# A change to a kernel

A Trainium2 kernel in raw Bass. Each change is traced through the code before it is run; then its result is given, and at the end why.

## The inputs

From the reference program:

~~~python
kernel_name = 'mk_flamingo_gated_d2_seqx_r8_9b69f9'
~~~

The reference program's inputs, by name, type and shape:

~~~text
x: float32 [32, 64, 128]
ctx_1024: float32 [32, 64, 128]
g_xattn: float32 [2]
g_ffn: float32 [2]
L0_xattn_Wq: float32 [128, 128]
L0_xattn_bq: float32 [128]
L0_xattn_Wk: float32 [128, 128]
L0_xattn_bk: float32 [128]
L0_xattn_Wv: float32 [128, 128]
L0_xattn_bv: float32 [128]
L0_xattn_Wo: float32 [128, 128]
L0_xattn_bo: float32 [128]
L0_ffn_Wr: float32 [128, 8]
L0_ffn_W1: float32 [8, 128, 512]
L0_ffn_b1: float32 [8, 512]
L0_ffn_W2: float32 [8, 512, 128]
L0_ffn_b2: float32 [8, 128]
L1_xattn_Wq: float32 [128, 128]
L1_xattn_bq: float32 [128]
L1_xattn_Wk: float32 [128, 128]
L1_xattn_bk: float32 [128]
L1_xattn_Wv: float32 [128, 128]
L1_xattn_bv: float32 [128]
L1_xattn_Wo: float32 [128, 128]
L1_xattn_bo: float32 [128]
L1_ffn_w_gate: float32 [352, 128]
L1_ffn_w_up: float32 [352, 128]
L1_ffn_w_down: float32 [128, 352]
~~~

## The kernel

This version passes the check below. Parts that the changes do not touch are left out, as marked.

~~~python
from contextlib import ExitStack
import numpy as np
import concourse.bass as bass
from concourse import mybir
F32 = mybir.dt.float32
I32 = mybir.dt.int32
ALU = mybir.AluOpType
ACT = mybir.ActivationFunctionType
AX = mybir.AxisListType.X
P = 128
B, S, D = 32, 64, 128
TILES = B * S // P
# ... lines 13 to 16 left out
MT = 3
# ... lines 18 to 20 left out
G4 = TILES // 4
PAIRS = TILES // 2
RPT = 2
MOE_TILES = (B * TOPK + E * (RPT - 1)) // RPT
SLOTS = RPT * MOE_TILES
# ... lines 26 to 30 left out
ROWS = B + SPARE
# ... lines 32 to 53 left out
class Steps:
# ... lines 55 to 58 left out
    def did(self, ins):
        ins.then_inc(self.sem, 1)
        self.n += 1
        return ins
# ... lines 63 to 69 left out
    def step(self, ins):
        self.did(ins)
        self.settle()
def build(nc, a):
    with ExitStack() as ctx:
        def sb(name, cols, dt=F32):
            return ctx.enter_context(nc.sbuf_tensor("s_" + name, [P] + list(cols), dt))
        x = sb("x", [TILES, D])
        xn = sb("xn", [TILES, D])
        xt = sb("xt", [ROWS * S])
        ctxS = sb("ctxT", [ROWS * S])
        ctxN = sb("ctxN", [TILES, D])
# ... lines 82 to 88 stand in the diff
                return v
            names = "abcdef"[:len(shape)]
            return v.rearrange(f"p ({' '.join(names)}) -> p {' '.join(names)}", **dict(zip(names, shape)))
        def carve(start, *shape):
            return shaped(region[:, start:start + int(np.prod(shape))], shape)
        taken = [0]
        def sm(*shape):
            lo = taken[0]
            taken[0] += int(np.prod(shape))
            return shaped(small[:, lo:taken[0]], shape)
        def pc(name, parts=P):
            lo, hi = COL[name]
            return par[0:parts, lo:hi]
# ... lines 102 to 104 left out
        acc = shaped(ctxS[:], (ROWS, S))
# ... lines 106 to 126 left out
        wguT, wdT = carve(24320, 2 * MT * P), carve(25088, MT, D)
# ... lines 128 to 136 left out
        y1 = carve(27904, 4, P)
# ... lines 138 to 140 left out
        hT = [carve(7040 + 2 * MT * P * i, 2, MT, P) for i in range(2)]
        stats, mv, ve, rstd = sm(TILES, 6), sm(TILES, 2), sm(TILES), sm(TILES)
        negmean, shift, spare = sm(TILES), sm(TILES), sm(1)
        tg, b64 = sm(4), sm(3, 8)
        mx = [sm(H) for _ in range(2)]
        pooled, lg, lmax, lidx, lidf = sm(B), sm(E), sm(8), sm(8).bitcast(mybir.dt.uint32), sm(2)
        ld, le, lw = sm(1), sm(1), sm(2)
        ls = sm(1)
        oh, mem, wt, wtT = sm(2, E), sm(E), sm(E), sm(B)
        tcol, tend, base2, rank = sm(NCOL), sm(MOE_TILES), sm(E), sm(E)
        slot_t, slot_k, ohs, ohb, ohw = sm(2, E), sm(2), sm(2, SLOTS), sm(SLOTS), sm(SLOTS)
# ... lines 152 to 170 stand in the diff
        xn_d xv_done xm_done xd_done xq_done xqt_done xqt_used gate_done gu_done sg_done hh_done hv_done hm_done hd_done hq_done ht_done ht_used dn_done x4_done out_done dve_d""".split()
        m = {n: ctx.enter_context(nc.semaphore(n)) for n in names}
        x_sem, ctx_sem = [m["ld_x0"], m["ld_x1"]], [m["ld_ctx0"], m["ld_ctx1"]]
        w_sem = [m[f"w{i}"] for i in range(6)]
        block = ctx.enter_context(nc.Block())
        scale = float(HD) ** -0.5
        ln = {"pool": 0}
        def ln_stats(dve, st, g0, g1):
            for t in range(g0, g1):
                st.did(dve.bn_stats(stats[:, t, :], x[:, t, :]))
            st.settle()
            for t in range(g0, g1):
                st.did(dve.bn_aggr(mv[:, t, :], stats[:, t, :]))
            st.settle()
            dve.tensor_scalar(negmean[:, g0:g1], mv[:, g0:g1, 0], -1.0, None, ALU.mult).then_inc(m["ve_ready"], 1)
            dve.tensor_scalar(ve[:, g0:g1], mv[:, g0:g1, 1], EPS, None, ALU.add).then_inc(m["ve_ready"], 1)
        def normalise(eng, g0, g1, done, nth):
            eng.wait_ge(m["rstd_ready"], nth)
            for t in range(g0, g1):
                if eng is nc.scalar:
                    ins = eng.activation(xn[:, t, :], x[:, t, :], ACT.Identity, bias=shift[:, t:t + 1], scale=rstd[:, t:t + 1])
                else:
                    ins = eng.tensor_scalar(xn[:, t, :], x[:, t, :], rstd[:, t:t + 1], shift[:, t:t + 1], ALU.mult, ALU.add)
                ins.then_inc(done, 1)
        def powers(pool, g0, g1):
            ln["pool"] += 1
            pool.wait_ge(m["ve_ready"], 2 * ln["pool"])
            pool.tensor_tensor(rstd[:, g0:g1], ve[:, g0:g1], pc("half")[:, g0:g1], ALU.pow).then_inc(m["pow_done"], 1)
            pool.wait_ge(m["pow_done"], ln["pool"])
            pool.tensor_tensor(shift[:, g0:g1], negmean[:, g0:g1], rstd[:, g0:g1], ALU.mult).then_inc(m["rstd_ready"], 1)
# ... lines 201 to 219 left out
        def _(sp):
# ... lines 221 to 242 left out
            for q in range(PAIRS):
                sp.wait_ge(m["x4_done"], q + 1)
                sp.dma_start(out[q], x[:, 2 * q:2 * q + 2, :]).then_inc(m["out_done"], 16)
            sp.wait_ge(m["out_done"], 16 * PAIRS)
        @block.gpsimd
        def _(pool):
# ... lines 249 to 253 left out
            pool.memset(acc[:, B:ROWS, :], 0.0).then_inc(m["spare_zero"], 1)
            def bias_rows():
                pool.wait_ge(m["ld_rest"], 16)
                pool.tensor_copy(bvrep, pc("bv_col")[:, H:H + 1].broadcast_to([P, P])).then_inc(m["bias_rows"], 1)
                pool.tensor_copy(borow, pc("ident")[:, H:H + 1].broadcast_to([P, P])).then_inc(m["bias_rows"], 1)
            def head_blocks(g):
# ... lines 260 to 262 left out
                for j in range(8):
                    pool.tensor_scalar(kbd[g % 2][:, j, :], cols, hmask[:, j:j + 1], None, ALU.mult).then_inc(m["kbd_done"], 1)
            pool.wait_ge(m["hmask_ready"], 2)
            for r in range(2 * G4):
# ... lines 267 to 270 left out
                dst = (kT if r < G4 else qT)[:, 8 * (r % G4):8 * (r % G4) + 8, :]
                pool.tensor_tensor(dst, rt[r % 2][0], rt[r % 2][1], ALU.add).then_inc(m["rope_sum"], 1)
                if r == 3:
                    bias_rows()
            def bias_added(g):
                pool.wait_ge(m["xn_a_late" if g >= 2 else "xn_a"], 4 * (g % 2) + 4)
                pool.wait_ge(m["bias_ready"], 1)
                pool.tensor_tensor(x[:, 4 * g:4 * g + 4, :], x[:, 4 * g:4 * g + 4, :],
                                   bout.unsqueeze(1).broadcast_to([P, 4, D]), ALU.add).then_inc(m["x_biased"], 1)
# ... lines 280 to 289 left out
            pool.wait_ge(m["tr2_used"], G4)
# ... lines 291 to 302 left out
            pool.wait_ge(m["wsc_ready"], 1)
            pool.tensor_tensor(blocks(wv), blocks(wnat), spread(win, NB_W), ALU.mult).then_inc(m["wv_ready"], 1)
            gather(6, 7)
            pool.wait_ge(m["wabs_ready"], 1)
            pool.tensor_tensor(blocks(wm), blocks(wm), spread(win, NB_W), ALU.mult).then_inc(m["wm_ready"], 1)
            gather(7, 8)
            pool.wait_ge(m["wm_ready"], 1)
            pool.tensor_scalar(wm, wm, FINE, 1.5, ALU.mult, ALU.max).then_inc(m["wm_ready"], 1)
            gather(8, 10)
            pool.wait_ge(m["wv_ready"], 1)
            pool.wait_ge(m["wm_ready"], 2)
            pool.tensor_tensor(wd_, wm, wv, ALU.subtract).then_inc(m["wm_ready"], 1)
            gather(10, 11)
            pool.wait_ge(m["wm_ready"], 3)
            pool.tensor_tensor(wd_, wm, wd_, ALU.subtract).then_inc(m["wm_ready"], 1)
            gather(11, 12)
            pool.wait_ge(m["wm_ready"], 4)
            fp4_unscale(pool, wd_, wsc, NB_W, wv).then_inc(m["wq_ready"], 1)
# ... lines 321 to 326 stand in the diff
                pool.tensor_tensor(of1[:, 2 * q:2 * q + 2, :], of1[:, 2 * q:2 * q + 2, :], of2[:, 2 * q:2 * q + 2, :],
                                   ALU.add).then_inc(m["of_ready"], 1)
            def x_unscale(g):
                pool.wait_ge(m["xd_done"], g + 1)
                fp4_unscale(pool, qd[g % 2], xsc[g % 2], 4 * D // BLK, qv[g % 2]).then_inc(m["xq_done"], 1)
# ... lines 332 to 352 left out
        def _(act):
# ... lines 354 to 359 left out
            act.activation(tg, pc("gate"), ACT.Tanh).then_inc(m["gates"], 1)
            def values_kept(r):
                act.wait_ge(m["v_done"], r + 1)
                for half in range(2):
                    rows = slice(S * half, S * half + S)
                    src = ps[rows, 4 + r % 2, :].rearrange("p (b c h d) -> p b c h d", b=4, c=8, h=2)[:, :, :, half, :]
                    lo = (HD + 1) * half
                    act.copy(vbd[rows, 4 * r:4 * r + 4, :, lo:lo + HD], src).then_inc(m["v_used"], 1)
            def x_transposed(g):
                act.wait_ge(m["tr1"], g + 1)
                act.copy(xt[:, 512 * g:512 * g + 512], ps[:, 6 + g % 2, :]).then_inc(m["tr1_used"], 1)
# ... lines 371 to 377 left out
            def second_blocks(first):
# ... lines 379 to 381 left out
                for j in range(first, first + 4):
                    act.activation(kbd[1][:, j, :], cols, ACT.Identity, scale=hmask[:, j:j + 1]).then_inc(m["kbd_second"], 1)
# ... lines 384 to 391 left out
            def exponent(t):
                act.wait_ge(m["s_sub"], t + 1)
                act.activation(pr[t % 2], ssub[t % 2].rearrange("p h s -> p (h s)"), ACT.Exp, scale=scale).then_inc(m["exp_done"], 1)
# ... lines 395 to 399 left out
            def output_turned(t):
                act.wait_ge(m["at_done"], t + 1)
                act.copy(anT[t % 2], ps[:, 6 + t % 2, 2 * P:3 * P]).then_inc(m["at_copied"], 1)
            def context_turned(g):
                act.wait_ge(m["cf_done"], g + 1)
                act.copy(ctxF[:, 512 * g:512 * g + 512], ps[:, CTX_BANK[g], :]).then_inc(m["cf_used"], 1)
            def tokens_turned(g):
                act.wait_ge(m["tr2"], g + 1)
                act.copy(xt[:, 512 * g:512 * g + 512], ps[:, g, :]).then_inc(m["tr2_used"], 1)
            def kv_turned(n):
                act.wait_ge(m["kv_done"], n + 1)
                z, bank = (kf, 6 + n % 2) if n < G4 else (vf, 2 + n % 2)
                act.copy(z[:, 8 * (n % G4):8 * (n % G4) + 8].rearrange("p b c s -> p (b c s)"), ps[:, bank, :]).then_inc(m["kv_used"], 1)
# ... lines 413 to 436 left out
            act.copy(acc[:, 0:B, :], ps[:, 2, 0:B].unsqueeze(2).broadcast_to([P, B, S])).then_inc(m["acc_ready"], 1)
            kv_turned(1)
            def gelu(j):
                act.wait_ge(m["h_done"], j + 1)
                for c in range(FC):
                    ins = act.activation(hg[j % 3][:, c, :], ps[:, j % 3, RPT * S * c:RPT * S * (c + 1)], ACT.Gelu,
                                         bias=wbuf[j % 6][:, FF + FC * D + c:FF + FC * D + c + 1])
                ins.then_inc(m["hg_done"], 1)
            preload(ACT.Gelu)
            for j in range(MOE_TILES):
                gelu(j)
                if j == 6:
                    act.wait_ge(m["ld_ffn"], 16)
                    act.activation(wm, wnat, ACT.Abs).then_inc(m["wabs_ready"], 1)
            preload(ACT.Exp)
# ... lines 452 to 458 stand in the diff
            def heads_turned(k):
                act.wait_ge(m["hs_done"], k + 1)
                act.copy(cfs, ps[:, 4:6, 0:P]).then_inc(m["hs_read"], 1)
                act.wait_ge(m["hs_turned"], k + 1)
                act.copy(cfT.rearrange("p a b -> p (a b)"), ps[:, 6, 0:2 * P]).then_inc(m["cf_ready"], 1)
# ... lines 464 to 466 left out
            def turn_gx(k):
                act.wait_ge(m["lags_turned"], k + 1)
                if k:
                    act.wait_ge(m["g_done"], 4 * k)
                act.copy(gx, ps[:, 6, 0:P].rearrange("p (t h) -> p t h", h=H).unsqueeze(3).broadcast_to([P, TILES // 2, H, HD])
# ... lines 472 to 483 stand in the diff
            heads_turned(1)
            kv_turned(4)
            turn_gx(0)
# ... lines 487 to 497 left out
            def turned_x(g):
# ... lines 499 to 501 left out
                act.copy(xqT[g % 2], ps[:, 0, :]).then_inc(m["xqt_used"], 1)
# ... lines 503 to 505 left out
            def magnitude(q):
                act.wait_ge(m["hv_done"], q + 1)
                if q >= 2:
                    act.wait_ge(m["hd_done"], q - 1)
                act.activation(hm[q % 2], hh[q % 2].rearrange("p a n -> p (a n)"), ACT.Abs, scale=FINE).then_inc(m["hm_done"], 1)
            def x_magnitude(g):
                act.wait_ge(m["xv_done"], g + 1)
# ... lines 513 to 536 stand in the diff
                    turned_x(q // 2 + 1)
        @block.vector
        def _(dve):
            st = Steps(dve, m["dve_a"])
# ... lines 541 to 543 left out
            dve.tensor_reduce(hsum, pc("ident").rearrange("p (h d) -> p h d", d=HD), AX, ALU.add).then_inc(m["hmask_ready"], 1)
            dve.wait_ge(m["hmask_ready"], 1)
            dve.tensor_tensor(hmask, hsum[:, 0:8], hsum[:, 8:H], ALU.add).then_inc(m["hmask_ready"], 1)
            for r in range(2 * G4):
# ... lines 548 to 555 left out
                for j, table in enumerate(("cos", "sin")):
                    dve.scalar_tensor_tensor(
                        rt[r % 2][j], ps[:, 2 * (r % 2) + j, :].rearrange("p (b s) -> p b s", s=S), par[:, col + j:col + j + 1],
                        pc(table).unsqueeze(1).broadcast_to([P, 8, S]), ALU.add, ALU.mult).then_inc(m["rope_half"], 1)
                if r in (2, 5):
                    dve.wait_ge(m["rope_sum"], 1)
                    dve.wait_ge(m["hmask_ready"], 2)
                    for j in range(0 if r == 2 else 4, 4 if r == 2 else 8):
                        dve.tensor_scalar(kbd[0][:, j, :], kT[:, 0:8, :].rearrange("p b s -> p (b s)"), hmask[:, j:j + 1], None,
                                          ALU.mult).then_inc(m["kbd_first"], 1)
# ... lines 566 to 574 left out
            def subtract(t):
# ... lines 576 to 578 left out
                else:
                    dve.wait_ge(m["rope_sum"], 2 * G4 - 1 + t)
# ... lines 581 to 585 left out
            def divide(t):
                dve.wait_ge(m["rl_done"], t + 1)
                dve.tensor_tensor(an[t % 2].rearrange("p (h d) -> p h d", d=HD), values_out(t % 2)[:, :, 0:HD],
                                  rl[t % 2].unsqueeze(2).broadcast_to([P, H, HD]), ALU.mult).then_inc(m["an_done"], 1)
            def add_out(t):
                dve.wait_ge(m["y_done"], t + 1)
                dve.wait_ge(m["x_biased"], t // 4 + 1)
                dve.scalar_tensor_tensor(x[:, t, :], ps[:, 6 + t % 2, 3 * P:4 * P], tg[:, 0:1], x[:, t, :],
                                         ALU.mult, ALU.add).then_inc(m["x1_done"], 1)
# ... lines 595 to 598 left out
            dve.tensor_scalar(bout, ps[:, 4, 0:D], tg[:, 0:1], None, ALU.mult).then_inc(m["bias_ready"], 1)
            row_max(1)
            subtract(1)
            for t in range(TILES):
# ... lines 603 to 610 left out
                if t in (9, 13, 15):
                    g0, g1 = {9: (0, 8), 13: (8, 12), 15: (12, 15)}[t]
                    dve.wait_ge(m["x1_done"], g1)
                    ln_stats(dve, st, g0, g1)
                if t == 14:
                    normalise(dve, 8, 12, m["xn_b_late"], 4)
            add_out(TILES - 1)
# ... lines 618 to 623 stand in the diff
                dve.tensor_reduce(pooled[:, 8 * g:8 * g + 8], xt[:, 512 * g:512 * g + 512].rearrange("p (b s) -> p b s", s=S),
                                  AX, ALU.add).then_inc(m["pooled_ready"], 1)
            pool_group(0)
            normalise(dve, TILES - 1, TILES, m["xn_b_late"], 6)
# ... lines 628 to 631 left out
            sr.step(dve.tensor_scalar(lg[0:B], ps[0:B, 1, 0:E], 1.0 / S, None, ALU.mult))
# ... lines 633 to 638 left out
            dve.tensor_tensor(mem[0:B], oh[0:B, 0, :], oh[0:B, 1, :], ALU.add).then_inc(m["route_in"], 1)
# ... lines 640 to 643 left out
            dve.tensor_scalar(tcol[0:E], tcol[0:E], 1.5 * 2 ** 23, 1.5 * 2 ** 23, ALU.add, ALU.subtract).then_inc(m["route_in"], 1)
# ... lines 645 to 659 left out
            dve.tensor_tensor(ohb[0:B], ohs[0:B, 0, :], ohs[0:B, 1, :], ALU.add).then_inc(m["route_in"], 1)
# ... lines 661 to 672 left out
            dve.scalar_tensor_tensor(wt[0:B], oh[0:B, 1, :], lw[0:B, 1:2], wt[0:B], ALU.mult, ALU.add).then_inc(m["wt_ready"], 1)
            dve.scalar_tensor_tensor(ohw[0:B], ohs[0:B, 1, :], lw[0:B, 1:2], ohw[0:B], ALU.mult, ALU.add).then_inc(m["wt_ready"], 1)
# ... lines 675 to 677 left out
            dve.tensor_copy(wB, ps[:, 1, 0:SLOTS]).then_inc(m["weights_spread"], 1)
# ... lines 679 to 685 left out
            def collect(j, rows):
                dve.wait_ge(m["y2_done"], j + 1)
                if j:
                    dve.wait_ge(m["acc_done"], RPT * j)
                for k, b in enumerate(rows):
                    row = acc[:, bass.ds(b, 1), :].rearrange("p a s -> p (a s)")
                    w = wB[:, RPT * j + k:RPT * j + k + 1]
                    dve.scalar_tensor_tensor(row, ps[:, 4 + j % 2, S * k:S * k + S], w, row, ALU.mult, ALU.add).then_inc(m["acc_done"], 1)
            rows = rows_of(0)
            for i in range(CODES):
# ... lines 696 to 699 left out
                if i == 1:
                    dve.wait_ge(m["ld_ffn"], 16)
                    sr.did(dve.tensor_reduce(wmx, blocks(wnat), AX, ALU.max, apply_absolute_value=True))
                if i == 2:
                    sr.settle()
                    sr.step(dve.tensor_scalar(wsc, wmx, FINE / 6.0, FINE * 1e-12, ALU.mult, ALU.max))
                    sr.did(dve.reciprocal(win, wsc))
                if i == 3:
                    sr.settle()
                    dve.tensor_scalar(win, win, 1.0 - 2.0 ** -24, None, ALU.mult).then_inc(m["wsc_ready"], 1)
            dve.wait_ge(m["acc_done"], SLOTS)
            dc = Steps(dve, m["dve_c"])
# ... lines 712 to 720 stand in the diff
                rows = slice(8 * g, 8 * g + 8)
                dve.wait_ge(m["q_done"], g + 1)
                dve.wait_ge(m["kv_used"], g + 1)
                qps = ps[:, 2 * (g % 2) + 1, :].rearrange("p (b c s) -> p b c s", c=2, s=DFT)
                for z, k in ((pp, kf[:, rows]), (pq, kf[:, rows, ::-1, :])):
                    dve.tensor_tensor(z[:, rows], qps, k, ALU.mult).then_inc(m["pp_done"], 1)
            def best_lags(k):
# ... lines 728 to 730 left out
                for b in range(2):
                    dc.did(dve.max(v8[:, b, :], corr[:, b, :]))
                dc.settle()
# ... lines 734 to 739 left out
                dc.step(dve.scalar_tensor_tensor(sel, rest, -0.5 * FAR, ec, ALU.is_le, ALU.mult))
                dc.step(dve.tensor_reduce(s4, sel, AX, ALU.add))
                dc.step(dve.reciprocal(s4, s4))
                if k:
                    dve.wait_ge(m["lags_turned"], k)
                dve.tensor_tensor(gw, sel, s4.unsqueeze(2).broadcast_to([P, 2, S]), ALU.mult).then_inc(m["lags_ready"], 1)
            def roll_values(q):
                dve.wait_ge(m["kv_used"], G4 + q // 2 + 1)
                dve.wait_ge(m["g_done"], q + 1)
                rows = slice(4 * q, 4 * q + 4)
                for z, (o, v) in enumerate(((of1, vf[:, rows]), (of2, vf[:, rows, ::-1, :]))):
                    gps = ps[:, q % 2, :].rearrange("p (t z u c s) -> p z t u c s", t=2, z=2, u=2, c=2)[:, z]
# ... lines 752 to 757 stand in the diff
            for g in range(G4):
                moe_out(g)
            dve.tensor_scalar(bo1g, pc("bo1"), tg[:, 2:3], None, ALU.mult).then_inc(m["bo_scaled"], 1)
# ... lines 761 to 767 left out
            products(3)
            best_lags(0)
            best_lags(1)
# ... lines 771 to 781 stand in the diff
                u = g % 2
                dve.wait_ge(m["xn_d"], 4 * g + 4)
                if g >= 2:
                    dve.wait_ge(m["xqt_done"], g - 1)
                fp4_scale(dve, dd, xn[:, 4 * g:4 * g + 4, :].rearrange("p t d -> p (t d)"), 4 * D // BLK,
                          xmx[u], xsc[u], xin[u], qv[u]).then_inc(m["xv_done"], 1)
            def x_round(g):
                dve.wait_ge(m["xm_done"], g + 1)
                fp4_round(dve, dd, qv[g % 2], qm[g % 2], qd[g % 2]).then_inc(m["xd_done"], 1)
            def pair_step(q):
                u, w, n3 = q % 2, (q - 1) % 2, q % 3
                first, second = q < PAIRS, 1 <= q <= PAIRS
                if first:
                    dve.wait_ge(m["sg_done"], q + 1)
                    dve.wait_ge(m["gu_done"], q + 1)
                    dve.tensor_tensor(hh[u], sg[u], ps[:, 3:5, 0:MLP], ALU.mult).then_inc(m["hh_done"], 1)
                if second:
                    dve.wait_ge(m["hm_done"], q)
                    dd.step(fp4_off(dve, hd[w], hm[w], hh[w].rearrange("p a n -> p (a n)")))
                    fp4_off(dve, hd[w], hm[w], hd[w]).then_inc(m["hd_done"], 1)
                if first:
                    if q >= 3:
                        dve.wait_ge(m["hq_done"], q - 2)
# ... lines 805 to 824 stand in the diff
            out_and_stats(1)
            x_scale(0)
            roll_values(6)
            roll_values(7)
            x_round(0)
# ... lines 830 to 836 stand in the diff
                if q in (1, 3):
                    x_scale((q + 3) // 2)
        @block.tensor
        def _(pe):
            mm, tr = pe.matmul, pe.transpose
            ident = pc("ident")
            pe.wait_ge(m["ld_par"], 16)
            pe.wait_ge(m["ld_ctx0"], 16)
            def project(r):
                src = ctxT if r < G4 else shaped(xt[:, 0:B * S], (B, S))
                cols = src[:, 8 * (r % G4):8 * (r % G4) + 8, :].rearrange("p b s -> p (b s)")
# ... lines 848 to 851 left out
                mm(ps[:, 2 * (r % 2) + 1, :], pc(w[1]), cols, start=True, stop=True).then_inc(m["proj"], 1)
# ... lines 853 to 889 left out
            def keys_queries(t):
# ... lines 891 to 897 left out
                pe.wait_ge(m["rope_sum"], G4 + g + 1)
                if t >= 2:
                    pe.wait_ge(m["s_sub"], t - 1)
                else:
                    pe.wait_ge(m["rope_half"], 4 * G4 - 2 + 2 * t)
# ... lines 903 to 920 left out
            def weigh_values(t):
# ... lines 922 to 924 left out
                else:
                    pe.wait_ge(m["tr1_used"], G4)
# ... lines 927 to 932 left out
            def turn_output(t):
                pe.wait_ge(m["an_done"], t + 1)
                tr(ps[:, 6 + t % 2, 2 * P:3 * P], an[t % 2], ident).then_inc(m["at_done"], 1)
            def project_out(t):
                pe.wait_ge(m["at_copied"], t + 1)
                mm(ps[:, 6 + t % 2, 3 * P:4 * P], anT[t % 2], pc("wo_t"), start=True, stop=True).then_inc(m["y_done"], 1)
# ... lines 939 to 957 left out
            pe.wait_ge(m["v_used"], 4 * G4)
            pe.wait_ge(m["bias_rows"], 2)
            mm(ps[:, 4, 0:D], bvrep, pc("wo_t"), start=True, stop=False)
            mm(ps[:, 4, 0:D], borow, pc("wo0")[:, 0:D], start=False, stop=True).then_inc(m["bias_product"], 1)
# ... lines 962 to 992 left out
            def context_kv(n, first=0, last=4):
                bank = 6 + n % 2 if n < G4 else 2 + n % 2
                if first == 0:
                    pe.wait_ge(m["cf_used"], (2, 3, 3, G4)[n] if n < G4 else G4)
                    if 2 <= n < G4 or n >= G4 + 2:
                        pe.wait_ge(m["kv_used"], n - 1)
                    elif n == G4:
                        pe.wait_ge(m["xf_used"], G4)
                    elif n == G4 + 1:
                        pe.wait_ge(m["pp_done"], 2 * G4)
# ... lines 1003 to 1014 left out
            mm(ps[0:B, 1, 0:E], pooled, pc("wr"), start=True, stop=True).then_inc(m["route_mm"], 1)
# ... lines 1016 to 1020 left out
            mm(ps[0:B, 2, 0:E], pc("before_b", B), mem[0:B], start=True, stop=True).then_inc(m["route_mm"], 1)
# ... lines 1022 to 1024 left out
            mm(ps[0:B, 0, 0:E], tcol[0:E, 0:B], pc("before_e", E), start=True, stop=True).then_inc(m["route_mm"], 1)
            context_tiles(11, 12)
            pe.wait_ge(m["route_in"], 3)
            pe.wait_ge(m["tr2_used"], G4)
            mm(ps[0:1, 3, 0:MOE_TILES], pc("ones", E)[:, 0:1], tend[0:E], start=True, stop=True).then_inc(m["route_mm"], 1)
            context_tiles(12, 15)
            pe.wait_ge(m["route_in"], 4)
            mm(ps[0:1, 0, 0:SLOTS], pc("bcol", B), ohb[0:B], start=True, stop=True).then_inc(m["route_mm"], 1)
# ... lines 1033 to 1035 left out
            tr(ps[0:E, 3, P:P + B], wt[0:B], pc("ident", B)[:, 0:B]).then_inc(m["wt_turned"], 1)
            pe.wait_ge(m["wt_ready"], 2)
            mm(ps[:, 1, 0:SLOTS], pc("ones", B), ohw[0:B], start=True, stop=True).then_inc(m["wt_turned"], 1)
            context_kv(0, 2, 4)
            pe.wait_ge(m["wt_copied"], 1)
            mm(ps[:, 2, 0:B], pc("b2", E), wtT[0:E], start=True, stop=True).then_inc(m["b2_done"], 1)
            context_kv(1)
            def hidden(j):
                w = wbuf[j % 6]
                pe.wait_ge(w_sem[j % 6], 16 * (j // 6 + 1))
                pe.wait_ge(m["xg_done"], RPT * (j + 1))
# ... lines 1047 to 1053 left out
            def second(j):
                w = wbuf[j % 6]
                pe.wait_ge(m["hg_done"], j + 1)
                if j >= 2:
                    pe.wait_ge(m["acc_done"], RPT * (j - 1))
                elif j == 0:
                    pe.wait_ge(m["cf_used"], G4)
# ... lines 1061 to 1070 left out
            def turn_weights(g):
                pe.wait_ge(m["wq_ready"], 1)
                pe.wait_ge(*((m["wq_used"], 1) if g == 2 else (m["kv_used"], 7 + g)))
                for k in range(MT):
                    if g < 2:
                        ins = tr(ps[:, 2 + g % 2, P * k:P * k + P], wv[:, P * (MT * g + k):P * (MT * g + k) + P], ident)
                    else:
                        n = min(P, MLP - P * k)
# ... lines 1079 to 1090 stand in the diff
                    pe.wait_ge(m["xf_used"], g - 1)
                for k in range(4):
                    pe.wait_ge(*((m["xn_c_late"], k + 1) if g == 3 else (m["xn_c"], 4 * g + k + 1)))
                    ins = mm(ps[:, 2 * (g % 2), P * k:P * k + P], xn[:, 4 * g + k, :], pc("dft"), start=True, stop=True)
                ins.then_inc(m["xf_done"], 1)
            def queries(g):
# ... lines 1097 to 1099 left out
                mm(ps[:, 2 * (g % 2) + 1, :], pc("wq1"), xf[:, 512 * g:512 * g + 512], start=True, stop=False)
                frequency_bias(2 * (g % 2) + 1, 0).then_inc(m["q_done"], 1)
            def sum_heads(g):
                pe.wait_ge(m["pp_done"], 2 * g + 2)
                if g == 0:
                    pe.wait_ge(m["x2_done"], G4)
# ... lines 1106 to 1116 left out
            def correlate(h):
                pe.wait_ge(m["hs_read"], h + 1)
                pe.wait_ge(m["kv_used"], G4)
                for n in range(2):
                    ins = tr(ps[:, 6, P * n:P * n + P], cfs[:, n, :], ident)
                ins.then_inc(m["hs_turned"], 1)
                pe.wait_ge(m["cf_ready"], h + 1)
                if h:
                    pe.wait_ge(m["corr_read"], h)
                for n, w in enumerate(("idft_p", "idft_r")):
# ... lines 1127 to 1137 stand in the diff
            queries(1)
            to_frequency(2)
            sum_heads(0)
            queries(2)
# ... lines 1142 to 1149 left out
            def turn_lags(h):
                pe.wait_ge(m["lags_ready"], h + 1)
                if h:
                    pe.wait_ge(m["gx_ready"], h)
                tr(ps[:, 6, 0:P], gw.rearrange("p b s -> p (b s)"), ident).then_inc(m["lags_turned"], 1)
            def spectrum(q):
                pe.wait_ge(m["gx_ready"], q // 4 + 1)
                if q >= 2:
                    pe.wait_ge(m["of_done"], 2 * (q - 1))
                for k in range(2):
                    ins = mm(ps[:, q % 2, 2 * P * k:2 * P * k + 2 * P], gx[:, (2 * q + k) % 8].rearrange("p h d -> p (h d)"),
                             pc("dft_g"), start=True, stop=True)
                ins.then_inc(m["g_done"], 1)
            def out_product(g):
                pe.wait_ge(m["of_ready"], 2 * g + 2)
                for k in range(4):
# ... lines 1166 to 1175 stand in the diff
            spectrum(1)
            turn_lags(1)
            spectrum(2)
            context_kv(6)
# ... lines 1180 to 1204 left out
            def gate_up(q):
                pe.wait_ge(m["xqt_used"], q // 2 + 1)
                pe.wait_ge(*((m["sg_done"], q) if q else (m["of_done"], 2 * PAIRS)))
                pe.wait_ge(m["wq_used"], 3)
                for n in range(2):
                    if n:
                        pe.wait_ge(*((m["hh_done"], q) if q else (m["y1_ready"], G4)))
                    for t in range(2):
                        lo = P * (2 * (q % 2) + t)
                        ins = mm(ps[:, 1 + 2 * n + t, 0:MLP], xqT[(q // 2) % 2][:, lo:lo + P], wguT[:, MT * P * n:MT * P * n + MLP],
                                 start=True, stop=True)
                    ins.then_inc(m["gu_done" if n else "gate_done"], 1)
            def turn_h(q):
                pe.wait_ge(m["hq_done"], q + 1)
                if q:
                    pe.wait_ge(m["ht_used"], q)
                else:
                    pe.wait_ge(m["x3_done"], G4)
                for t in range(2):
                    for k in range(MT):
                        n = min(P, MLP - P * k)
                        ins = tr(ps[0:n, 5 + t, P * k:P * k + P], hq[q % 2][:, t, P * k:P * k + n], ident)
                ins.then_inc(m["ht_done"], 1)
            def down(q):
# ... lines 1229 to 1238 stand in the diff
            gate_up(0)
            for q in range(PAIRS + 2):
                if q + 1 < PAIRS:
# ... lines 1242 to 1244 left out
                if 1 <= q <= PAIRS:
# ... lines 1246 to 1248 left out
                if PAIRS - 2 <= q <= PAIRS:
                    keep_clock(9 if q == PAIRS - 2 else 3, 0)
                if q in (0, 2, 4):
                    turn_x(q // 2 + 1)
def _constants():
# ... lines 1254 to 1290 left out
    g1 = np.concatenate([cos, cos])
    g1[DFT] = alt
# ... lines 1293 to 1352 left out
~~~

## The check

Each version is built for the chip and then run in the instruction-level simulator with its race detector on. The run must end, and the outputs must be finite and agree with the reference within bounds. A version can fail by a data race, a semaphore race, a deadlock, NaN or inf, wrong values, a read of memory that it has not written, or a refusal by the build. The simulator fills memory that was never written with NaN and refuses most reads of bytes that still belong to an earlier tile. The race detector takes semaphore waits and drains, with what follows from them, as order. Queue order serves between TensorE's matmuls and transposes, except in the row-tile case below; on another engine it does not order a compute instruction's write after an earlier compute instruction's read, whatever the distance. It also counts as data races, when nothing orders them, two engines on one PSUM bank and 32-partition quadrant, reads included; two matmuls from different row tiles of one tiling mode into one bank and quadrant; and two Pool instructions in which different Q7 cores both read or both write the same 16 partitions, the cores being counted from each operand's start partition. A wait on an engine's compute instruction covers its earlier compute instructions. Most reads of SBUF or PSUM bytes last written under another tensor's name are refused, padding included.

## Change 1, to the kernel above

~~~diff
--- before.py
+++ after.py
@@ -82,7 +82,7 @@
         par = sb("par", [NPAR])
         wall = sb("wall", [E, WEXP])
         region = sb("region", [28480])
-        small = sb("small", [2136])
+        small = sb("small", [2264])
         ps = ctx.enter_context(nc.psum_tensor("ps", [P, 8, 512], F32))
         def shaped(v, shape):
             if len(shape) == 1:
@@ -152,19 +152,20 @@
         pk, pk1, packed, experts = sm(SLOTS), sm(CODES), sm(CODES).bitcast(I32), sm(MOE_TILES).bitcast(I32)
         v8, s4 = sm(2, 8), sm(2)
         bo1g = sm(D)
+        identg = sm(P)
         wmx, wsc, win = sm(NB_W), sm(NB_W), sm(NB_W)
         xmx, xsc, xin = ([sm(4 * D // BLK) for _ in range(2)] for _ in range(3))
         NH = MLP // BLK
         hsc, hin = ([sm(2 * NH) for _ in range(3)] for _ in range(2))
         hmx = [sm(2 * NH, 2)[:, :, 0] for _ in range(3)]
-        assert taken[0] <= 2136, taken[0]
+        assert taken[0] <= 2264, taken[0]
         names = """ld_par ld_x0 ld_x1 ld_ctx0 ld_ctx1 ld_rest ld_ctxn ld_wall ld_ffn kbd_first kbd_second kbd_done spare_zero vbd_zero vbd_half hmask_ready bias_rows bias_product bias_ready x_biased gates preloaded
         ve_ready pow_done rstd_ready xn_a xn_a_late dve_a proj rope_half rope_sum v_done v_used tr1 tr1_used
         s_done mx_done s_sub exp_done tp_done pt_done pv_done rl_done an_done at_done at_copied y_done x1_done
         xn_b xn_b_late tr2 tr2_used pool_sums pooled_ready route_mm route_in dve_r ld_ready le_ready experts_ready packed_ready weights_spread wt_ready wt_turned wt_copied b2_done acc_ready
         cf_done cf_used kv_done kv_used bias64_ready
         w0 w1 w2 w3 w4 w5 xg_done h_done hg_done y2_done acc_done
-        wsc_ready wabs_ready wv_ready wm_ready wq_ready wq_tr wq_used bo_scaled bo_added
+        wsc_ready wabs_ready wv_ready wm_ready wq_ready wq_tr wq_used bo_scaled bo_added ident_scaled x2_read x3_read
         x2_tr x2_done xn_c xn_c_late xf_done xf_used q_done pp_done hs_done hs_read hs_turned cf_ready corr_done corr_read
         dve_c lead_ready lead_exp lags_ready lags_turned gx_ready g_done of_done of_ready
         y1_done y1_ready o_done x3_done
@@ -321,6 +322,7 @@
             gather(12, CODES)
             for g in range(G4):
                 powers(pool, 4 * g, 4 * g + 4)
+            pool.wait_ge(m["x2_done"], G4)
             normalise(pool, 12, 16, m["xn_c_late"], 10)
             def values_added(q):
                 pool.wait_ge(m["of_done"], 2 * q + 2)
@@ -452,7 +454,15 @@
             def weights_turned(g):
                 act.wait_ge(m["wq_tr"], g + 1)
                 dst = wdT.rearrange("p c d -> p (c d)") if g == 2 else wguT[:, MT * P * g:MT * P * (g + 1)]
-                act.copy(dst, ps[:, 2 + g % 2, 0:MT * P]).then_inc(m["wq_used"], 1)
+                src = ps[:, 2 + g % 2, 0:MT * P]
+                ins = act.activation(dst, src, ACT.Identity, scale=tg[:, 3:4]) if g == 2 else act.copy(dst, src)
+                ins.then_inc(m["wq_used"], 1)
+            def experts_added(g):
+                act.wait_ge(m["x2_tr"], g + 1)
+                act.copy(x[:, 4 * g:4 * g + 4, :].rearrange("p t d -> p (t d)"), ps[:, 4 + g % 2, :]).then_inc(m["x2_done"], 1)
+            def attention_added(g):
+                act.wait_ge(m["o_done"], g + 1)
+                act.copy(x[:, 4 * g:4 * g + 4, :].rearrange("p t d -> p (t d)"), ps[:, 5 + g % 2, :]).then_inc(m["x3_done"], 1)
             def x_turned(g):
                 act.wait_ge(m["xf_done"], g + 1)
                 act.copy(xf[:, 512 * g:512 * g + 512], ps[:, 2 * (g % 2), :]).then_inc(m["xf_used"], 1)
@@ -472,12 +482,19 @@
                          ).then_inc(m["gx_ready"], 1)
             def y1_turned(g):
                 act.wait_ge(m["y1_done"], g + 1)
-                act.copy(y1.rearrange("p a b -> p (a b)"), ps[:, 4, :]).then_inc(m["y1_ready"], 1)
+                act.activation(y1.rearrange("p a b -> p (a b)"), ps[:, 4, :], ACT.Identity, scale=tg[:, 2:3]).then_inc(m["y1_ready"], 1)
             kv_turned(2)
+            experts_added(0)
             kv_turned(3)
-            for g in range(3):
-                normalise(act, 4 * g, 4 * g + 4, m["xn_c"], 7 + g)
-                x_turned(g)
+            experts_added(1)
+            normalise(act, 0, 4, m["xn_c"], 7)
+            experts_added(2)
+            x_turned(0)
+            experts_added(3)
+            normalise(act, 4, 8, m["xn_c"], 8)
+            x_turned(1)
+            normalise(act, 8, 12, m["xn_c"], 9)
+            x_turned(2)
             x_turned(3)
             heads_turned(0)
             exp_lead(0)
@@ -513,24 +530,33 @@
                 if g >= 2:
                     act.wait_ge(m["xd_done"], g - 1)
                 act.activation(qm[g % 2], qv[g % 2], ACT.Abs, scale=FINE).then_inc(m["xm_done"], 1)
+            attention_added(0)
             normalise(act, 0, 4, m["xn_d"], 11)
             y1_turned(2)
+            attention_added(1)
             normalise(act, 4, 8, m["xn_d"], 12)
             x_magnitude(0)
             y1_turned(3)
+            attention_added(2)
+            attention_added(3)
             turned_x(0)
             normalise(act, 8, 12, m["xn_d"], 13)
             silu(0)
             x_magnitude(1)
             normalise(act, 12, 16, m["xn_d"], 14)
-            for q in range(PAIRS + 1):
+            def finish(q):
+                act.wait_ge(m["dn_done"], q + 1)
+                act.copy(x[:, 2 * q:2 * q + 2, :].rearrange("p t d -> p (t d)"), ps[:, 7, 0:2 * D]).then_inc(m["x4_done"], 1)
+            for q in range(PAIRS + 2):
                 if q + 1 < PAIRS:
                     silu(q + 1)
                 if q < PAIRS:
                     magnitude(q)
                 if q in (1, 3):
                     x_magnitude((q + 3) // 2)
-                if q >= 1:
+                if q >= 2:
+                    finish(q - 2)
+                if 1 <= q <= PAIRS:
                     act.wait_ge(m["ht_done"], q)
                     act.copy(hT[(q - 1) % 2].rearrange("p a k b -> p a (k b)"), ps[:, 5:7, 0:MT * P]).then_inc(m["ht_used"], 1)
                 if q in (0, 2, 4):
@@ -618,6 +644,7 @@
             dve.wait_ge(m["x1_done"], TILES)
             ln_stats(dve, st, TILES - 1, TILES)
             sr = Steps(dve, m["dve_r"])
+            dve.tensor_scalar(identg, pc("ident"), tg[:, 1:2], None, ALU.mult).then_inc(m["ident_scaled"], 1)
             dve.tensor_scalar(b64, pc("bias1").unsqueeze(2).broadcast_to([P, 3, 8]), float(S), None, ALU.mult).then_inc(m["bias64_ready"], 1)
             def pool_group(g):
                 dve.wait_ge(m["tr2_used"], g + 1)
@@ -712,9 +739,6 @@
             def group(z, g):
                 return z[:, 4 * g:4 * g + 4, :].rearrange("p t d -> p (t d)")
             def moe_out(g):
-                dve.wait_ge(m["x2_tr"], g + 1)
-                dve.scalar_tensor_tensor(group(x, g), ps[:, 4 + g % 2, :], tg[:, 1:2], group(x, g),
-                                         ALU.mult, ALU.add).then_inc(m["x2_done"], 1)
                 dve.wait_ge(m["x2_done"], g + 1)
                 ln_stats(dve, dc, 4 * g, 4 * g + 4)
             def products(g):
@@ -752,6 +776,7 @@
                     dve.tensor_tensor(o[:, 2 * q:2 * q + 2, :], gps, v, ALU.mult).then_inc(m["of_done"], 1)
             def bias_added(g):
                 dve.wait_ge(m["bo_scaled"], 1)
+                dve.wait_ge(m["x2_done"], g + 1)
                 dve.wait_ge(*((m["xn_c_late"], 4) if g == 3 else (m["xn_c"], 4 * g + 4)))
                 dve.tensor_tensor(x[:, 4 * g:4 * g + 4, :], x[:, 4 * g:4 * g + 4, :],
                                   bo1g.unsqueeze(1).broadcast_to([P, 4, D]), ALU.add).then_inc(m["bo_added"], 1)
@@ -771,11 +796,7 @@
             for q in range(4):
                 roll_values(q)
             dd = Steps(dve, m["dve_d"])
-            def attention_out(g):
-                dve.wait_ge(m["bo_added"], g + 1)
-                dve.wait_ge(m["o_done"], g + 1)
-                dve.scalar_tensor_tensor(group(x, g), ps[:, 5, :], tg[:, 2:3], group(x, g), ALU.mult, ALU.add).then_inc(m["x3_done"], 1)
-            def x_stats(g):
+            def out_and_stats(g):
                 dve.wait_ge(m["x3_done"], g + 1)
                 ln_stats(dve, dd, 4 * g, 4 * g + 4)
             def x_scale(g):
@@ -805,20 +826,11 @@
                     dve.wait_ge(m["hh_done"], q + 1)
                     flat = hh[u].rearrange("p a n -> p (a n)")
                     k = dd.mark(dve.tensor_reduce(hmx[n3], blocks(flat), AX, ALU.max, apply_absolute_value=True))
-                if q >= 3:
-                    finish(q - 3)
                 if first:
                     dd.after(k)
                     dd.step(dve.tensor_scalar(hsc[n3], hmx[n3], FINE / 6.0, FINE * 1e-12, ALU.mult, ALU.max))
                     dd.step(dve.reciprocal(hin[n3], hsc[n3]))
                     fp4_shrunk(dve, blocks(flat), blocks(flat), spread(hin[n3], 2 * NH)).then_inc(m["hv_done"], 1)
-            def finish(q):
-                dve.wait_ge(m["dn_done"], q + 1)
-                both = x[:, 2 * q:2 * q + 2, :].rearrange("p t d -> p (t d)")
-                dve.scalar_tensor_tensor(both, ps[:, 7, 0:2 * D], tg[:, 3:4], both, ALU.mult, ALU.add).then_inc(m["x4_done"], 1)
-            def out_and_stats(g):
-                attention_out(g)
-                x_stats(g)
             out_and_stats(0)
             roll_values(4)
             roll_values(5)
@@ -830,7 +842,7 @@
             out_and_stats(2)
             out_and_stats(3)
             x_scale(1)
-            for q in range(PAIRS + 3):
+            for q in range(PAIRS + 1):
                 pair_step(q)
                 if q in (0, 2, 4):
                     x_round(q // 2 + 1)
@@ -1079,12 +1091,16 @@
                         lo = 2 * MT * P + P * k
                         ins = tr(ps[0:n, 2, P * k:P * k + P], wv[:, lo:lo + n], ident)
                 ins.then_inc(m["wq_tr"], 1)
-            def turn_experts(g):
+            def add_experts(g):
+                if g < 2:
+                    pe.wait_ge(m["acc_done"], SLOTS - RPT * (1 - g))
+                else:
+                    pe.wait_ge(m["x2_done"], g - 1)
+                mm(ps[:, 4 + g % 2, :], ident, x[:, 4 * g:4 * g + 4, :].rearrange("p t d -> p (t d)"), start=True, stop=False)
                 pe.wait_ge(m["acc_done"], SLOTS)
-                if g >= 2:
-                    pe.wait_ge(m["x2_done"], g - 1)
                 for k in range(4):
-                    ins = tr(ps[:, 4 + g % 2, P * k:P * k + P], acc[:, 8 * g + 2 * k:8 * g + 2 * k + 2, :].rearrange("p b s -> p (b s)"), ident)
+                    ins = mm(ps[:, 4 + g % 2, P * k:P * k + P], acc[:, 8 * g + 2 * k:8 * g + 2 * k + 2, :].rearrange("p b s -> p (b s)"), identg,
+                             start=False, stop=(k == 3))
                 ins.then_inc(m["x2_tr"], 1)
             def to_frequency(g):
                 if g >= 2:
@@ -1127,11 +1143,11 @@
                     ins = mm(ps[:, 7, 0:P], cfT[:, n, :], pc(w), start=(n == 0), stop=(n == 1))
                 ins.then_inc(m["corr_done"], 1)
             context_kv(2)
-            turn_experts(0)
-            turn_experts(1)
+            add_experts(0)
+            add_experts(1)
             context_kv(3)
-            turn_experts(2)
-            turn_experts(3)
+            add_experts(2)
+            add_experts(3)
             to_frequency(0)
             queries(0)
             to_frequency(1)
@@ -1166,10 +1182,15 @@
                     ins = mm(ps[:, 4, P * k:P * k + P], of1[:, 4 * g + k, :], pc("wo1"), start=True, stop=True)
                 ins.then_inc(m["y1_done"], 1)
             def out_tokens(g):
+                pe.wait_ge(m["bo_added"], g + 1)
+                if g == 0:
+                    pe.wait_ge(m["gx_ready"], 2)
+                if g >= 2:
+                    pe.wait_ge(m["x3_done"], g - 1)
+                bank = 5 + g % 2
+                mm(ps[:, bank, :], ident, x[:, 4 * g:4 * g + 4, :].rearrange("p t d -> p (t d)"), start=True, stop=False)
                 pe.wait_ge(m["y1_ready"], g + 1)
-                if g:
-                    pe.wait_ge(m["x3_done"], g)
-                mm(ps[:, 5, :], pc("idft_o"), y1.rearrange("p a b -> p (a b)"), start=True, stop=True).then_inc(m["o_done"], 1)
+                mm(ps[:, bank, :], pc("idft_o"), y1.rearrange("p a b -> p (a b)"), start=False, stop=True).then_inc(m["o_done"], 1)
             turn_lags(0)
             spectrum(0)
             context_kv(5)
@@ -1229,10 +1250,12 @@
                 pe.wait_ge(m["ht_used"], q + 1)
                 if q:
                     pe.wait_ge(m["x4_done"], q)
+                mm(ps[:, 7, 0:2 * D], ident, x[:, 2 * q:2 * q + 2, :].rearrange("p t d -> p (t d)"), start=True, stop=False)
                 for t in range(2):
                     for k in range(MT):
                         n = min(P, MLP - P * k)
-                        ins = mm(ps[:, 7, D * t:D * t + D], hT[q % 2][0:n, t, k, :], wdT[0:n, k, :], start=(k == 0), stop=(k == MT - 1))
+                        ins = mm(ps[:, 7, D * t:D * t + D], hT[q % 2][0:n, t, k, :], wdT[0:n, k, :],
+                             start=False, stop=(t == 1 and k == MT - 1))
                 ins.then_inc(m["dn_done"], 1)
             turn_x(0)
             keep_clock(2, 7)
~~~

### Trace

1. The hunks, in order.
 - `small` grows by 128 columns to 2264. `identg = sm(P)` is added, with names `ident_scaled x2_read x3_read`.
 - Pool gains `wait_ge(x2_done, G4)`.
 - ACT: wdT is scaled by `tg[:, 3:4]`. New `experts_added` copies bank 4+g%2 to x, and `attention_added` copies bank 5+g%2 to x. `y1_turned` is scaled by `tg[:, 2:3]`. `finish` moves to ACT, and its loop becomes PAIRS+2.
 - DVE: identg is written, the x2/x3/x4 writers are removed, and `bias_added` gains an x2_done wait. Its loop becomes PAIRS+1.
 - PE: `add_experts`, `out_tokens` and `down` first put x into PSUM through ident, then accumulate.

2. Space and new names. The growth is 512 bytes per partition, and the assert moves with it. identg is written by DVE before the pooling and the collects. PE reads it after `acc_done >= SLOTS`, a later DVE increment, so the write is covered. `ident_scaled`, `x2_read` and `x3_read` have no waiter in the printed lines, which is harmless.

3. Does the arithmetic hold? `ident.T @ x` gives x. `acc_block.T @ identg` gives out[token, n] = acc[n, token]·tg[n], and tg was already used as a per-partition scalar on token partitions, so each gate is one value on all partitions. y1 times gate 2 then idft equals the old order. wdT times gate 3 equals the old product, and the fp4 rounding is already done in wv. Only fp32 rounding differs.

4. Accumulation bits. `add_experts` starts with `start=True` over all 512 columns of the bank. The Trainium skill's PSUM page says this clears the bank's bits and overwrites, and that later matmuls without it add where the bit is set. The four 128-column matmuls with `start=False` therefore add. `down` starts with columns 0:256 of bank 7, and both halves add. `out_tokens` uses 512 then 512. No second start falls inside a group.

5. `add_experts(0)` writes bank 4 after `acc_done >= SLOTS - 2`, with the last collect perhaps still reading. Is that read in bank 4? `collect(j)` reads bank 4+j%2. MOE_TILES = (32·TOPK + E)/2; TOPK and E are on unprinted lines. `mem` is the sum of two one-hots, so TOPK = 2, and `L0_ffn_Wr` is [128, 8], so E = 8. That gives MOE_TILES = 36 and SLOTS = 72. The last j is 35, in bank 5; acc_done 70 finishes j=34 in bank 4. g=1 waits for 72, so bank 5 is free. The parity closes it, given that E.

6. x reads in `add_experts`. x was last written by `add_out` on DVE, before any acc_done, so it is ordered. `experts_added(g)` overwrites x after x2_tr, which covers PE's read. Earlier normalise reads lead to tr2, the routing and acc_done.

7. Deadlock around x2. ACT: kv 2, experts 0, kv 3, experts 1, normalise 7, experts 2, x_turned 0, experts 3. PE: kv 2, add 0, add 1, kv 3, add 2 (x2_done 1), add 3 (x2_done 2), to_frequency 0 (xn_c 4). Normalise 7 needs rstd from Pool, from DVE's `moe_out(0)`, from x2_done 1. x_turned(0) needs xf_done 1, which needs only xn_c 4 and add 3. All are met earlier in the queues. `sum_heads(0)` waits for x2_done 4 before it reuses banks 4 and 5.

8. ACT reading its own x. Normalise 7 reads tiles 0-3 after rstd_ready 7; the chain ACT copy, x2_done, DVE stats, ve_ready, Pool, rstd_ready orders it. Pool's normalise 10 waits for x2_done as well. DVE's bias waits for x2_done and xn_c, so its write follows the normalise reads.

9. `out_tokens`. g=0 uses bank 5 and g=1 uses bank 6. The last ACT read of bank 6 is `turn_gx(1)`, closed by `gx_ready >= 2`; `heads_turned(1)` read banks 4-5 earlier on ACT, and the same wait covers it. g=2 waits for x3_done 1 and g=3 for 2, each covering its bank. `turn_h(0)` writes banks 5 and 6 after x3_done 4. The x read waits for `bo_added`, so it sees the biased x.

10. Does the earlier blocking close a cycle? `turn_gx(1)` waits for g_done 4, so spectrum(3) must precede `out_tokens(0)` on PE; that order is on left-out lines. `bo_added` calls are also left out, but the old `attention_out` waited on them from the same DVE queue, so they come before the dd section.

11. The x3 chain by hand. attention_added(0) gives x3_done 1, then DVE stats(0), rolls 4 and 5, of_ready 6, out_product(2), y1_turned(2), attention_added(1), DVE stats(1). Then x_scale(0) needs xn_d 4, already issued. Rolls 6 and 7 feed out_product(3) and y1_turned(3); x_magnitude(0) precedes that and needs only x_scale(0). `out_tokens(3)` needs x3_done 2. No cycle. y1 is overwritten after a later product's y1_done; bank 4's reuse requires that product to follow out_tokens(g-1) on PE.

12. Tail. ACT iteration q runs finish(q-2), then takes ht_done q. down(q-2) needs ht_used q-1 and x4_done q-2, both from ACT iteration q-1 or earlier. gate_up(q+1) needs sg_done q+1 and hh_done q+1, fed by earlier silu and DVE work. For q=0 nothing is finished. For q=5, finish(3) waits for down(3), which needs ht_used 4 from iteration 4. At q=9, finish(7) meets down(7), since PE also runs to PAIRS+1. hT[(q-1)%2] is rewritten after dn_done q-1, which covers down(q-3).

13. Did the removed DVE `finish` close anything else? hd[w] at q was last read by Pool for pair q-3. hm_done q comes after ACT's ht_done q-2, hence after hq_done q-2. hsc has the printed hq_done wait. hin follows through hv_done and hm_done. x writes by `finish` follow x3_done 4 and the normalise reads through xn_d, gate, hidden and dn_done.

14. tg read by ACT in the new scales: its Tanh write was consumed by DVE for bout, and ACT has since waited on DVE results; the DVE gates wait itself is among lines left out. Identity with a pointer scale is a form already used.

15. Weighing. No printed fault is found. The riskiest new access is the start matmul into bank 4 at acc_done SLOTS-2, closed by `4 + j % 2` with 36 tiles. The next is the gx_ready wait against an unprinted PE order. The forecast is a pass.

Verdict before the run: it passes the check (chance of passing: 80 in 100).

### Result

The version passed the check. It also gave the right result on a Trainium2 chip.

## Why change 1 passed

A near version failed with a data race:

~~~text
PsumBankConflict: PSUM bank conflict (core 0): Activation READ(ps) and the earlier DVE READ(ps) both use PSUM bank 4, partitions 0-31, and nothing orders them: the earlier instruction is DVE instruction #318 and engine Activation is only synchronized with DVE instructions through #314.
Prior Instruction I-3793 : DVE BNStats out=[dt.float32@s_small_set+18:[[2264, 128], [1, 6]]] in=[dt.float32@ps_set+2432:[[4096, 128], [1, 128]]]  update:S[dve_c]++1
Current Instruction I-2207 : ACT TensorCopy wait:S[x2_tr]>=1 out=[dt.float32@s_x_set:[[2048, 128], [1, 512]]] in=[dt.float32@ps_set+2048:[[4096, 128], [1, 512]]]  update:S[x2_done]++1
~~~

From that version to this one (the hunks that bear on the fault; 3 others are left out):

~~~diff
--- before.py
+++ after.py
@@ -177,10 +177,8 @@
         scale = float(HD) ** -0.5
         ln = {"pool": 0}
-        def ln_stats(dve, st, g0, g1, src=None, read=None):
+        def ln_stats(dve, st, g0, g1):
             for t in range(g0, g1):
-                st.did(dve.bn_stats(stats[:, t, :], x[:, t, :] if src is None else src[:, P * (t - g0):P * (t - g0) + P]))
+                st.did(dve.bn_stats(stats[:, t, :], x[:, t, :]))
             st.settle()
-            if read is not None:
-                read()
             for t in range(g0, g1):
                 st.did(dve.bn_aggr(mv[:, t, :], stats[:, t, :]))
@@ -742,6 +740,6 @@
                 return z[:, 4 * g:4 * g + 4, :].rearrange("p t d -> p (t d)")
             def moe_out(g):
-                dve.wait_ge(m["x2_tr"], g + 1)
-                ln_stats(dve, dc, 4 * g, 4 * g + 4, ps[:, 4 + g % 2, :])
+                dve.wait_ge(m["x2_done"], g + 1)
+                ln_stats(dve, dc, 4 * g, 4 * g + 4)
             def products(g):
                 rows = slice(8 * g, 8 * g + 8)
@@ -800,6 +798,6 @@
             dd = Steps(dve, m["dve_d"])
             def out_and_stats(g):
-                dve.wait_ge(m["o_done"], g + 1)
-                ln_stats(dve, dd, 4 * g, 4 * g + 4, ps[:, 5 + g % 2, :])
+                dve.wait_ge(m["x3_done"], g + 1)
+                ln_stats(dve, dd, 4 * g, 4 * g + 4)
             def x_scale(g):
                 u = g % 2
~~~

The easiest place to break was the statistics beside the new ACT evacuation. `experts_added` waits for `x2_tr` and reads `ps[:, 4 + g % 2, :]`. In this version `moe_out` waits for `x2_done`, which that copy increments, and `ln_stats` reads only `x[:, t, :]`. The one wait orders the read of x after ACT's write and leaves ACT the only reader of the bank at that point.

The near version let `moe_out` wait for `x2_tr` too and take its statistics from `ps[:, 4 + g % 2, :]`. Both engines were thus released by the same PE increment, with nothing between them. The message fits g = 0: the ACT read starts at 2048 = 4·512, bank 4, and the BNStats read at 2432 = 2048 + 384, the fourth tile of the same bank.

`out_and_stats` had the same shape on `o_done` and banks 5 and 6; that pair was not run to a message. It now waits for `x3_done`.

The deciding rule is in the message and in the Trainium skill's PSUM page: two engines on one bank and quadrant must be ordered, reads against reads included. The page reports it as a hardware error with mostly wrong data for colliding readers. The chip run of the near version is not shown.

The trace in hindsight. Step 8 decided it, with "ACT copy, x2_done, DVE stats, ve_ready, Pool, rstd_ready". It used the chain for x alone and did not ask whether DVE could read the bank beside ACT, which is the near version's fault; step 15 named other accesses as riskiest. Step 11 repeats the chain through x3_done. Recounted: given TOPK 2 and E 8, (64 + 8)/2 = 36 tiles, 72 slots, the wait of 70 and last tile 35 in bank 5. Step 5 inferred both constants; steps 10, 11 and 14 rested on left-out PE order, `bias_added` calls and DVE's gates wait. The pass shows no race or deadlock there.

To carry over. When PSUM evacuation moves to another engine, check that any second engine wanting the result is ordered with the evacuation, here by waiting for the evacuation's own increment and reading the SBUF copy, since two reads of one bank and quadrant conflict when both wait only for the matmul.
